# A change to a kernel

A Trainium2 kernel in raw Bass. Each change is traced through the code before it is run; then its result is given, and at the end why.

## The kernel

This version passes the check below. Parts that the changes do not touch are left out, as marked.

~~~python
from contextlib import ExitStack
import numpy as np
import concourse.bass as bass
import concourse.mybir as mybir
F32 = mybir.dt.float32
F32R = mybir.dt.float32r
BF16 = mybir.dt.bfloat16
I32 = mybir.dt.int32
U32 = mybir.dt.uint32
ALU = mybir.AluOpType
ACT = mybir.ActivationFunctionType
AX = mybir.AxisListType
P = 128
LN_EPS = 1e-5
TILE = 256
TP = TILE // P
CREDIT = 1000
# ... lines 18 to 26 left out
        self.book, self.name, self.n = book, name, n
# ... lines 28 to 38 left out
class Counter:
    def __init__(self, book, name, step, credit=CREDIT):
        self.book, self.name, self.step = book, name, step
# ... lines 42 to 46 left out
    def mark(self, instruction):
        instruction.then_inc(self.sem, self.step)
        self.count += self.step
        return Tick(self, self.count, self.book.loop)
class Queue:
    def __init__(self, book, name, engine):
        self.book, self.name, self.engine = book, name, engine
        self.counter = Counter(book, f"done_{name}", 1)
        self.seen = {}
    def wait(self, *ticks):
        for t in ticks:
            if t is None:
                continue
            loop, value = t.loop, t.value
            if loop is not None and not loop.open:
                value += (loop.n - 1) * loop.per(t.counter)
                loop = None
            key = (t.counter, loop)
            if self.seen.get(key, -1) >= value:
                continue
            self.seen[key] = value
            if loop is None:
                self.engine.wait_ge(t.counter.sem, value)
            else:
                self.engine.wait_ge(t.counter.sem, loop.index * loop.per(t.counter) + value)
    def done(self, instruction):
        return self.counter.mark(instruction)
class Book:
# ... lines 75 to 77 left out
        self.queues = [Queue(self, n, e) for n, e in (
            ("pe", nc.tensor), ("act", nc.scalar), ("dve", nc.vector), ("pool", nc.gpsimd), ("sp", nc.sync))]
        self.names = 0
    def dma(self, name, credit=CREDIT):
        return Counter(self, name, 16, credit)
# ... lines 83 to 94 left out
def bcast(ap, shape):
    return ap.to_broadcast(list(shape))
class Net:
    def __init__(self, nc, ctx, known, io):
        self.nc, self.ctx, self.io = nc, ctx, io
        self.book = Book(nc, ctx, known)
        self.PE, self.A, self.V, self.G, self.S = self.book.queues
        self.psum = ctx.enter_context(nc.psum_tensor("psum", [P, 8, 512], F32))
        self.scratch = None
    def note(self, key, tick):
        book = self.book
        book.events[book.loop.name][key] = tick
        book.found[("event", book.loop.name, key)] = (tick.counter.name, tick.value - tick.loop.start[tick.counter])
    def prev(self, key):
        book, loop = self.book, self.book.loop
        if ("event", loop.name, key) not in book.known:
            return None
        name, offset = book.known[("event", loop.name, key)]
        counter = next(c for c in book.counters if c.name == name)
        return Tick(counter, loop.start[counter] + offset - loop.per(counter), loop)
    def settle(self, *queues):
        ticks = [Tick(q.counter, q.counter.count) for q in self.book.queues]
        for q in queues or self.book.queues:
            q.wait(*ticks)
    def sb(self, name, shape, dt=F32, ctx=None):
        return (ctx or self.ctx).enter_context(self.nc.sbuf_tensor(name, shape, dt))
class Carry:
    def __init__(self, n, name):
        self.n, self.name, self.now = n, name, {}
    def get(self, key):
        if key in self.now:
            return self.now[key]
        if self.n.book.loop is not None:
            return self.n.prev(key)
        return self.n.book.events.get(self.name, {}).get(key)
    def put(self, key, tick):
        self.now[key] = tick
        if self.n.book.loop is not None:
            self.n.note(key, tick)
        return tick
# ... lines 135 to 143 left out
    nc, G = n.nc, n.G
    n.ident = n.sb("ident", [P, P])
# ... lines 146 to 148 left out
    n.before = n.sb("before", [P, P])
    n.eps = n.sb("eps", [P, 4])
# ... lines 151 to 155 left out
    def keep(t, pattern, base, mult, op=ALU.is_ge, fill=0.0):
# ... lines 157 to 170 left out
    for t, step, base in ((n.e_less, 1, -8), (n.steps, TILE, 0), (n.count, 1, 0)):
# ... lines 172 to 175 left out
HEADS, DH, HID, CHUNK = 4, 32, 64, 256
TPC = CHUNK // P
# ... lines 178 to 180 left out
def ttt_attention(n, x_all, y_all, stats, t_x):
    nc, io, PE, A, V, G, S, ps = n.nc, n.io, n.PE, n.A, n.V, n.G, n.S, n.psum
    NT = x_all.shape[1]
    NC = NT // TPC
    with ExitStack() as mem:
        sb = lambda name, shape, dt=F32: n.sb("t_" + name, shape, dt, mem)
        xT = sb("xT", [P, NT * P])
# ... lines 188 to 199 left out
        d_w = n.book.dma("ttt_weights")
        for dst, src in (
            (wraw[:, :, :], io["L0_attn_qkv_w"].rearrange("(a p) d -> p a d", p=P)),
            (lraw[:, :], io["L0_attn_lr_proj_w"]),
            (w02[:, 0], io["L0_attn_w0"].rearrange("h i d -> i h d")),
            (w02[:, 1], io["L0_attn_w2"].rearrange("h i d -> i h d")),
            (Wc[:, 2, :], io["L0_attn_w1"].rearrange("h o i -> (h o) i")),
            (nw[:, 0, :], io["L0_attn_q_norm_w"].rearrange("(a d) -> a d", a=1).to_broadcast([P, P])),
            (nw[:, 1, :], io["L0_attn_k_norm_w"].rearrange("(a d) -> a d", a=1).to_broadcast([P, P])),
# ... lines 209 to 214 stand in the diff
        nc.tensor.transpose(ps[:, 0, 384:396], lraw[:, :], n.ident[0:12, 0:12])
        for a in range(2):
            t = PE.done(nc.tensor.transpose(ps[:, 1, a * HID:(a + 1) * HID],
                                            w02[:, a].rearrange("i h d -> i (h d)"), n.ident[0:HID, 0:HID]))
        A.wait(t)
        A.done(nc.scalar.activation(wT[:, :], ps[:, 0, 0:384], ACT.Copy))
        t_wT = A.done(nc.scalar.activation(lwT[:, :], ps[:, 0, 384:396], ACT.Copy))
        V.wait(t, n.t_const)
        t_Wc = V.done(nc.vector.tensor_copy(Wc[:, 0:2, :], ps[:, 1, 0:2 * HID].rearrange("p (a i) -> p a i", a=2)))
        for k, (a, b, _) in enumerate(NS):
            n.t_aI = V.done(nc.vector.tensor_scalar(aI[:, k, :], n.ident[:, :], a / b, None, ALU.mult))
        V.wait(t_w)
# ... lines 227 to 229 left out
        NR = sb("NR", [P, 129])
        Wn = sb("Wn", [P, 3, HID])
        def row_norms(w, t_in, out, t_free):
            A.wait(t_in, t_free)
            t_sq = A.done(nc.scalar.activation(sqw[:, :, :], w[:, :, :], ACT.Square))
            PE.wait(t_sq, n.t_b3)
            t_s = PE.done(nc.tensor.matmul(ps[:, 3, 0:2 * HID], n.blocks[:, :], sqw[:, 0:2, :], start=True, stop=True))
            V.wait(t_sq)
            t_r = V.done(nc.vector.tensor_reduce(rs[:, 0:1], sqw[:, 2, :], AX.X, ALU.add))
            A.wait(t_s, t_r)
            t1 = A.done(nc.scalar.activation(out[:, 0:2 * HID], ps[:, 3, 0:2 * HID], ACT.Sqrt))
            return A.done(nc.scalar.activation(out[:, 128:129], rs[:, 0:1], ACT.Sqrt)), t1
        def blocks_of(m, t_w, *t_free):
            V.wait(t_w, *t_free)
            return V.done(nc.vector.tensor_tensor(WB[:, m, :, :], bcast(Wc[:, m, :].unsqueeze(1), [P, HEADS, HID]), n.mask4[:, :, :], ALU.mult))
        n.t_b3 = None
        V.wait(t_Wc)
        A.wait(t_w)
        t_N0, _ = row_norms(Wc, t_Wc, N0, None)
# ... lines 249 to 255 stand in the diff
        V.wait(k, t_lb)
        t_z = V.done(nc.vector.tensor_tensor(z[:, :].rearrange("p (a b) -> p a b", a=NT),
                                             ps[:, 2, 0:NT * 12].rearrange("p (a b) -> p a b", a=NT),
                                             bcast(lb[:, :].unsqueeze(1), [P, NT, 12]), ALU.add))
# ... lines 260 to 287 left out
        s2 = sb("s2", [P, 16])
        qTs, kTs, vTs = (sb(a, [P, CHUNK]) for a in ("qTs", "kTs", "vTs"))
# ... lines 290 to 296 stand in the diff
                lhs = xTs[:, t * P:(t + 1) * P]
                ev["p_qk"] = PE.done(nc.tensor.matmul(ps[:, 1, t * 256:(t + 1) * 256], lhs, wT[:, 0:256], start=True, stop=True))
                ev["used_xT"] = PE.done(nc.tensor.matmul(ps[:, 2, t * P:(t + 1) * P], lhs, wT[:, 256:384], start=True, stop=True))
            def weigh():
                k1, k2 = ev["p_qk"], ev["used_xT"]
                A.wait(k1, prev("s2"))
                ev["sq"] = A.done(nc.scalar.activation(sq[:, :, :].rearrange("p a b -> p (a b)"), ps[:, 1, :], ACT.Square))
                A.wait(k2, prev("turned"), prev("scaled"))
                ev["vv"] = A.done(nc.scalar.activation(vv[:, :, :].rearrange("p a b -> p (a b)"), ps[:, 2, 0:256], ACT.Copy))
                V.wait(ev["sq"], prev("turned"), prev("scaled"))
# ... lines 307 to 343 left out
            def transposes():
                PE.wait(ev["qk"], ev["vv"], *t_bank())
                for m in range(3):
                    for t in range(TPC):
                        src = vv[:, t, :] if m == 2 else qw[:, t, m * P:(m + 1) * P]
                        bank, at = ((0, 0), (0, 256), (2, 256))[m]
# ... lines 350 to 365 left out
        def prev(key):
            return n.prev(key) if n.book.loop is not None else n.book.events.get("scan", {}).get(key)
        def turn_w1():
            PE.wait(prev("WB2"), prev("y"))
            for g in range(2):
                t = PE.done(nc.tensor.transpose(ps[:, 7, g * P:(g + 1) * P],
                                                WB[:, 2, 2 * g:2 * g + 2, :].rearrange("p a b -> p (a b)"), n.ident[:, :]))
            return t
        def keep_w1(t):
            V.wait(t, prev("o"))
            return V.done(nc.vector.tensor_copy(W1T[:, :, :].rearrange("p a b -> p (a b)"), ps[:, 7, 0:256]))
        def forward_products(t_ready):
            PE.wait(prev("WB1"), t_ready, prev("X5"))
# ... lines 379 to 383 left out
            A.wait(t, prev("hq"))
# ... lines 385 to 388 left out
        def gate_job(t_q):
            G.wait(t_q, prev("o"))
# ... lines 391 to 393 left out
        def forward_output(t_h, t_w1t):
            PE.wait(t_h, t_w1t)
            for t in range(TPC):
                for g in range(2):
                    k = PE.done(nc.tensor.matmul(ps[:, 7, t * P:(t + 1) * P], hq[:, g * 256 + t * P:g * 256 + (t + 1) * P],
                                                 W1T[:, g, :], start=(g == 0), stop=(g == 1)))
            return k
        def residual(c, k):
            V.wait(k)
            yc = y_all[:, bass.ds(c * TPC, TPC), :]
            t_y = V.done(nc.vector.tensor_tensor(yc, ps[:, 7, 0:256].rearrange("p (a b) -> p a b", a=TPC),
                                                 x_all[:, bass.ds(c * TPC, TPC), :], ALU.add))
            V.wait(t_y)
            for t in range(TPC):
                t_st = V.done(nc.vector.bn_stats(stats[:, bass.ds(c * TPC + t, 1), :].rearrange("p a s -> p (a s)"),
                                                 y_all[:, bass.ds(c * TPC + t, 1), :].rearrange("p a d -> p (a d)")))
            return t_y, t_st
        def update(c):
# ... lines 412 to 415 left out
            PE.wait(prev("ready"))
            tk = [None] * 3
            for m, lhs in ((0, kTs), (1, kTs), (2, vTs)):
                PE.wait(prev(f"WB{m}"))
# ... lines 420 to 443 left out
            t_h = gate_job(t_qa)
            t_w1t = keep_w1(turn_w1())
            PE.wait(prev("X5"))
# ... lines 447 to 483 left out
            for it, (_, cb, cc) in enumerate(NS):
# ... lines 485 to 492 left out
                for m in range(3):
                    PE.wait(tAb[m])
                    tAA[m] = PE.done(nc.tensor.matmul(ps[:, 4 + m, P:2 * P], Ab[:, m, :], Ab[:, m, :], start=True, stop=True))
                    G.wait(tAb[m], prev("X5"))
# ... lines 497 to 513 left out
            t_Wn = V.done(nc.vector.scalar_tensor_tensor(Wn[:, :, :], ps[:, 4:7, 256:256 + HID], NS[-1][1], Wc[:, :, :], ALU.mult, ALU.add))
            n.note("X5", t_Wn)
            t_r, _ = row_norms(Wn, t_Wn, NR, None)
# ... lines 517 to 533 left out
            t_y, t_st = residual(c, k_o)
# ... lines 535 to 540 left out
            part()
        n.settle()
# ... lines 543 to 588 stand in the diff
    nc, V, G = n.nc, n.V, n.G
    NT, E = logits.shape[1:]
# ... lines 591 to 606 left out
def capacity(n, sb, logits, mx, hot, t_mx, t_hot, cap):
    nc, V, A, PE = n.nc, n.V, n.A, n.PE
    NT, E = hot.shape[1:]
    ps = n.psum
# ... lines 611 to 638 left out
    free = [None, None]
    for i in range(NT):
        s = i % 2
        V.wait(free[s])
# ... lines 643 to 655 left out
        free[s] = PE.done(k)
    V.wait(free[s], t_hot)
# ... lines 658 to 669 left out
def dispatch(n, sb, hot, t_hot, tiles, bank, slots, experts):
    nc, V, PE = n.nc, n.V, n.PE
    NT, E = hot.shape[1:]
    ps = n.psum
# ... lines 674 to 689 left out
    src, d = 0, 1
    while d < NT:
# ... lines 692 to 695 left out
        src, d = 1 - src, 2 * d
# ... lines 697 to 722 left out
    a = V.done(nc.vector.tensor_reduce(sl[:, :], pos[:, :, :], AX.X, ALU.add))
    V.wait(a)
    return V.done(nc.vector.tensor_copy(slots[:, :], sl[:, :])), t_te
def scatter(n, rows, x_all, slots, t_in, name):
    n.G.wait(*t_in)
    d = n.book.dma(name, 0)
# ... lines 729 to 747 stand in the diff
        self.x_rows, self.y_rows = (r.rearrange("(t p) d -> p t d", p=P) for r in (x_rows, y_rows))
        self.xt, self.xT, self.yT, self.yt = (sb("tile_" + a, [P, 2, TILE]) for a in ("x", "xT", "yT", "y"))
        self.bank_in, self.bank_out = bank_in, bank_out
        self.d_x = [n.book.dma(f"{name}_x{u}") for u in range(2)]
        self.d_y = [n.book.dma(f"{name}_y{u}") for u in range(2)]
    def load(self, t, u):
        n, c = self.n, self.c
        n.S.wait(c.get(f"in{u}"))
# ... lines 756 to 765 left out
    def turn_out(self, t, u):
# ... lines 767 to 775 left out
        n.S.wait(k)
        c.put(f"st{u}", self.d_y[u].mark(n.nc.sync.dma_start(
            self.y_rows[:, bass.ds(t * TP, TP), :], self.yt[:, u, :].rearrange("p (a d) -> p a d", a=TP))))
    def run(self, tiles, experts, prepare_up, prepare_down, up, down):
        def step(t, s, load=True, prep=True, out=True, dn=True):
# ... lines 781 to 802 left out
        step(0, 0, out=False, dn=False)
        step(1, 1, out=False)
        pairs = (tiles - 6) // 2
        self.c.loop(pairs, lambda i: [step(2 * i + 2 + u, u) for u in range(2)])
        for t in range(2 * pairs + 2, tiles + 2):
            if t < tiles:
                step(t, t % 2, t + 3 < tiles, t + 1 < tiles)
            else:
                self.turn_out(t - 2, t % 2)
# ... lines 812 to 818 stand in the diff
    NT = x_all.shape[1]
    cap = -(-NT * P * 5 // (4 * E))
# ... lines 821 to 840 stand in the diff
            nc.tensor.transpose(ps[:, 2, (c + 1) * E:(c + 2) * E], b1raw[:, c * P:(c + 1) * P], n.ident[0:E, 0:E])
        t = PE.done(nc.tensor.transpose(ps[:, 2, (FC + 1) * E:(FC + 2) * E], b2raw[:, :], n.ident[0:E, 0:E]))
        V.wait(t)
        t_rT = V.done(nc.vector.tensor_copy(rT[:, :], ps[:, 2, 0:E]))
# ... lines 845 to 851 stand in the diff
            t_xT = transpose_all(n, x_all, xT, t_x)
            PE.wait(t_b2)
            t_lg, logits = router(n, xT, rT[:, :], t_xT, 2)
            mx, hot, t_mx, t_hot = top_one(n, tb, logits, t_lg)
# ... lines 856 to 862 stand in the diff
        get, put = tl.c.get, tl.c.put
        S.wait(t_sc)
        V.wait(t_w, t_te)
        def prepare_up(e, u):
            V.wait(get(f"up{u}"))
            put(f"W1{u}", V.done(nc.vector.tensor_copy(W1s[:, u, :], W1[:, bass.ds(e * F, F)])))
# ... lines 869 to 874 left out
        def up(u):
            PE.wait(get(f"xT{u}"), get(f"W1{u}"), get(f"h{u}"))
            hp = ps[:, 2 * u:2 * u + 2, :].rearrange("p b t -> p (b t)")
            for c in range(FC):
                k = PE.done(nc.tensor.matmul(hp[:, c * TILE:(c + 1) * TILE], W1s[:, u, c * P:(c + 1) * P], tl.xT[:, u, :], start=True, stop=True))
                if c % 2:
                    A.wait(k, get(f"b1{u}"), get(f"dn{u}"))
                    for b in (c - 1, c):
                        r = A.done(nc.scalar.activation(h[:, u, b * TILE:(b + 1) * TILE], hp[:, b * TILE:(b + 1) * TILE], ACT.Relu,
                                                        bias=bs[:, u, b:b + 1]))
            put(f"up{u}", k)
            put(f"h{u}", r)
        def down(u):
            PE.wait(get(f"h{u}"), get(f"W2{u}"), get(f"yT{1 - u}"))
            for c in range(FC):
                k = nc.tensor.matmul(ps[:, 5, 0:TILE], W2s[:, u, c * P:(c + 1) * P], h[:, u, c * TILE:(c + 1) * TILE],
                                     start=(c == 0), stop=(c == FC - 1))
            put(f"dn{u}", PE.done(k))
# ... lines 893 to 903 stand in the diff
    D = 64
    QT = 512
    NU = T // QT
    pairs = io["L1_attn_Wq"].shape[1] // (2 * D)
    scale = 1.0 / float(np.sqrt(D))
    POOL = 704
    SLOT = ((0, 1), (2, 3))
    B_O, B_P, B_M = 4, 5, 6
# ... lines 912 to 919 stand in the diff
        Pb = sb("Pb", [P, 4, 2 * QT])
        acc = sb("acc", [P, 2, 2 * QT])
        Or = sb("Or", [P, 2, QT])
        On = sb("On", [P, QT])
        mx = sb("mx", [P, 2, 4, NU])
# ... lines 925 to 935 stand in the diff
            if n.book.loop is not None:
                return n.prev(key)
            return n.book.events.get("heads", {}).get(key)
        def put(key, tick):
            state[key] = tick
            if n.book.loop is not None:
# ... lines 942 to 958 stand in the diff
            k = PE.done(nc.tensor.matmul(ps[:, bank, :], Wk[:, par, h].rearrange("p a d -> p (a d)"), xT[:, at], start=True, stop=True))
            put(f"Wk{par}", k)
            A.wait(k, get(f"K{par}"))
            A.done(nc.scalar.activation(K1[:, par, h, at], ps[:, bank, :], ACT.Copy))
# ... lines 963 to 968 stand in the diff
            put(f"Kready{par}{h}", k)
        def values_job(par, qt, bank):
            PE.wait(get(f"dq{par}"), get(f"B{bank}"))
            for i in range(4):
                k = nc.tensor.matmul(ps[:, bank, i * P:(i + 1) * P], xT[:, (4 * qt + i) * P:(4 * qt + i + 1) * P], Wv[:, par, :], start=True, stop=True)
# ... lines 974 to 979 left out
        def queries_job(par, u, qt, h, bank):
            PE.wait(get(f"dq{par}"), get(f"B{bank}"))
# ... lines 982 to 987 left out
            k = A.done(nc.scalar.activation(full[D:P, :], ps[D:P, bank, :], ACT.Copy))
            put(f"B{bank}", k)
            G.wait(k, get("pool_last"))
            k = G.done(nc.gpsimd.tensor_tensor(M1[D:P, u, h, :], full[D:P, :], M1[D:P, u, h, :].bitcast(F32), ALU.subtract))
            put("full_read", put("pool_last", k))
# ... lines 993 to 999 stand in the diff
            put(f"mx{h}", V.done(nc.vector.tensor_reduce(mx[:, h, qc, quarter:quarter + 1], ps[:, bank, :], AX.X, ALU.max)))
            put(f"B{bank}", get(f"mx{h}"))
# ... lines 1002 to 1008 left out
        def row_job(u, h, bank):
            PE.wait(get(f"mx_read{h}"), get(f"B{bank}"))
            for qc in range(4):
                k = nc.tensor.matmul(ps[D:D + 1, bank, qc * P:(qc + 1) * P], nm[:, h, qc:qc + 1], n.ident[:, :], start=True, stop=True)
# ... lines 1013 to 1015 left out
            k = A.done(nc.scalar.activation(M2[D:D + 1, u, h, :], ps[D:D + 1, bank, :], ACT.Copy))
            put(f"B{bank}", k)
# ... lines 1018 to 1024 stand in the diff
                k = nc.tensor.matmul(ps[:, b[h], :], K2[0:D + 1, par, h, at], M2[0:D + 1, u, h, :], start=False, stop=True)
# ... lines 1026 to 1028 left out
            buf = step % 4
# ... lines 1030 to 1063 left out
        def sums_job(u, bank):
            PE.wait(get("addv"), get("addg"), get(f"B{bank}"))
# ... lines 1066 to 1068 left out
        def reciprocal_job(u, part, bank):
            at = slice(part * P, (part + 1) * P)
# ... lines 1071 to 1078 left out
        def output_job(par, qt, bank):
            PE.wait(get("On"), get(f"B{bank}"), get(f"do{par}"))
            k = PE.done(nc.tensor.matmul(ps[:, bank, :], Wo[:, par, :], On[:, :], start=True, stop=True))
            put("On_free", k)
            put(f"Wo{par}", k)
            yq = y_all[:, 4 * qt:4 * qt + 4, :]
            V.wait(k, get(f"y{qt}"))
# ... lines 1086 to 1100 stand in the diff
            for qt in range(NU):
                keys_job(0, qt, h, (6, 7, 0, 1)[qt])
        for k in range(8 * NU):
            max_job(0, 0, k, (2, 3, 6, 7)[k % 4])
            if k % 8 == 7:
                values_job(0, k // 8, 4 + k // 8 % 2)
# ... lines 1107 to 1115 stand in the diff
            units = 2 * NU
            for g in range(units):
                a, qt, u = g // NU, g % NU, g % 2
# ... lines 1119 to 1122 left out
                for kc in range(STEPS):
                    step = g * STEPS + kc
# ... lines 1125 to 1159 left out
                if qt == NU - 1:
                    put(f"K{a}", get(f"Klast{a}"))
                    if not last:
                        load_qkv(2 * i + a + 2, a)
                if qt == 0:
                    if not (last and a == 1):
# ... lines 1166 to 1174 stand in the diff
        state.clear()
        n.book.run("heads", pairs // 2 - 1, lambda i: (state.clear(), body(i, False)))
        state.clear()
        body(pairs // 2 - 1, True)
        sums_job(1, B_M + 1)
        for part in range(4):
# ... lines 1181 to 1199 stand in the diff
    FP, FL = FC * P, F - (FC - 1) * P
    NT = x_all.shape[1]
    tiles = n.tiles
    QT = 512
    with ExitStack() as mem:
        sb = lambda name, shape, dt=F32: n.sb("g_" + name, shape, dt, mem)
# ... lines 1206 to 1216 left out
        d_w = [n.book.dma(f"gated_weights{i}") for i in range(3)]
        S.wait(t_pad)
        full = (FC - 1) * P
        t_w = [None] * 3
        for part, dst, src in (
            (0, rT[:, :], io["L1_ffn_router_DE"]),
            (1, ws13[:, 0, 0:F], io["L1_ffn_ws1_DF"]), (1, ws13[:, 1, 0:F], io["L1_ffn_ws3_DF"]),
            (1, ws2[:, 0:FC - 1, :], io["L1_ffn_ws2_FD"][0:full, :].rearrange("(c p) d -> p c d", p=P)),
            (1, ws2[0:FL, FC - 1, :], io["L1_ffn_ws2_FD"][full:F, :]),
            (2, w13[:, :, 0, :], io["L1_ffn_w1_eDF"].rearrange("e p f -> p e f")),
            (2, w13[:, :, 1, :], io["L1_ffn_w3_eDF"].rearrange("e p f -> p e f")),
            (2, w2v[0:FL, :, FC - 1, :], io["L1_ffn_w2_eFD"][:, full:F, :].rearrange("e p d -> p e d")),
# ... lines 1229 to 1235 stand in the diff
            tb = lambda name, shape, dt=F32: n.sb("gr_" + name, shape, dt, tmp)
            gate = tb("gate", [P, NT])
            t_xT = transpose_all(n, x_all, xT, t_x)
            PE.wait(t_w[0])
            t_lg, logits = router(n, xT, rT[:, :], t_xT, 2)
# ... lines 1241 to 1244 left out
            t_xg = G.done(nc.gpsimd.tensor_tensor(xg[:, :, :], x_all[:, :, :], bcast(gate[:, :].unsqueeze(2), [P, NT, P]), ALU.mult))
            t_slots, t_te = dispatch(n, tb, hot, t_hot, tiles, 3, slots, experts)
            n.settle()
        t_sc = scatter(n, n.x_rows[1], xg, slots, (t_slots, t_xg, n.t_zero), "gated_scatter")
        sg = sb("sg", [P, FC, QT])
        hh = sb("hh", [P, FC, QT])
        def shared(i):
            PE.wait(n.prev("t"), n.prev("h"))
# ... lines 1253 to 1257 left out
            for c in range(FC):
                A.wait(ks[c], n.prev("h"))
# ... lines 1260 to 1263 left out
                V.wait(k, ks[FC + c], n.prev("down"))
                k = V.done(nc.vector.tensor_tensor(hh[:, c, :], ps[:, 3 + c, :], sg[:, c, :], ALU.mult))
            n.note("h", k)
            PE.wait(k, n.prev("y"))
# ... lines 1268 to 1273 left out
            at = bass.ds(i * 4, 4)
            n.note("y", V.done(nc.vector.tensor_tensor(y_all[:, at, :], ps[:, 6, :].rearrange("p (a d) -> p a d", a=4),
                                                       x_all[:, at, :], ALU.add)))
        PE.wait(t_w[1])
# ... lines 1278 to 1282 left out
        get, put = tl.c.get, tl.c.put
        S.wait(t_sc)
        V.wait(t_w[2], t_te)
# ... lines 1286 to 1291 left out
        def up(u):
            PE.wait(get(f"xT{u}"), get(f"w13{u}"), get("gated"))
            hp = ps[:, 0:6, :].rearrange("p b t -> p (b t)")
            at = [3 * u * 512 + b * TILE for b in range(6)]
# ... lines 1296 to 1305 left out
        def down(u):
# ... lines 1307 to 1309 left out
                                     start=(c == 0), stop=(c == FC - 1))
            put(f"dn{u}", PE.done(k))
# ... lines 1312 to 1318 stand in the diff
    with ExitStack() as ctx:
        n = Net(nc, ctx, known, io)
        NT = io["L0_attn_hidden_states"].shape[1] // P
        E = io["L0_ffn_W1"].shape[0]
        n.tiles = NT * P // TILE + E
        n.experts = E
        constants(n)
        x_all = n.sb("x_all", [P, NT, P])
        y_all = n.sb("y_all", [P, NT, P])
        stats = n.sb("stats", [P, NT, 6])
        n.mv = n.sb("mv", [P, NT, 2])
        n.sd = n.sb("sd", [P, NT])
        n.x_rows = [nc.dram_tensor(f"x_rows{i}", (n.tiles * TILE, P), F32, kind="Internal").ap() for i in range(2)]
        n.y_rows = [nc.dram_tensor(f"y_rows{i}", (n.tiles * TILE, P), F32, kind="Internal").ap() for i in range(2)]
# ... lines 1333 to 1341 left out
        src = io["L0_attn_hidden_states"] if not start else debug["x"]
        t_in = d_in.mark(nc.sync.dma_start(x_all[:, :, :], src.rearrange("b (t p) d -> p (b t) d", p=P)))
        n.V.wait(t_in)
        d = n.book.dma("dbg")
        def dump(name, src, t):
# ... lines 1347 to 1370 stand in the diff
        'L0_ffn_W2', 'L0_ffn_b2', 'L1_attn_Wq', 'L1_attn_Wk', 'L1_attn_Wv', 'L1_attn_Wo', 'L1_attn_bo',
        'L1_ffn_router_DE', 'L1_ffn_w1_eDF', 'L1_ffn_w3_eDF', 'L1_ffn_w2_eFD', 'L1_ffn_ws1_DF', 'L1_ffn_ws3_DF',
        'L1_ffn_ws2_FD']
def kernel(**inputs):
# ... lines 1375 to 1378 left out
    for _ in range(2):
        nc = _bacc.Bacc("TRN2", target_bir_lowering=False, num_devices=1)
        io = {name: nc.dram_tensor(f"in_{name}_dram", arrays[f"in_{name}_dram"].shape, F32, kind="ExternalInput").ap()
# ... lines 1382 to 1386 left out
~~~

## The check

Each version is built for the chip and then run in the instruction-level simulator with its race detector on. The run must end, and the outputs must be finite and agree with the reference within bounds. A version can fail by a data race, a semaphore race, a deadlock, NaN or inf, wrong values, a read of memory that it has not written, or a refusal by the build. The simulator fills memory that was never written with NaN and refuses most reads of bytes that still belong to an earlier tile.

## Change 1, to the kernel above

~~~diff
--- before.py
+++ after.py
@@ -209,6 +209,7 @@
             (lb[:, :], io["L0_attn_lr_proj_b"].rearrange("(a d) -> a d", a=1).to_broadcast([P, 12])),
         ):
             t_w = d_w.mark(nc.sync.dma_start(dst, src))
+        n.prefetch()
         PE.wait(t_w, n.t_const)
         for a in range(3):
             nc.tensor.transpose(ps[:, 0, a * P:(a + 1) * P], wraw[:, a, :], n.ident[:, :])
@@ -249,7 +250,7 @@
         V.wait(t_w)
         WB0 = {f"WB{m}": blocks_of(m, t_Wc) for m in range(3)}
         t_xT = transpose_all(n, x_all, xT, t_x, (4, 5, 6))
-        PE.wait(t_xT, t_wT)
+        PE.wait(*t_xT, t_wT)
         for i in range(NT):
             k = PE.done(nc.tensor.matmul(ps[:, 2, i * 12:(i + 1) * 12], xT[:, i * P:(i + 1) * P], lwT[:, :], start=True, stop=True))
         z, s_, w_, w2_, ac, lr = (sb(a, [P, NT * 12]) for a in ("z", "s_", "w_", "w2_", "ac", "lr"))
@@ -290,7 +291,7 @@
         k0s, k2s, v1s = (sb(f"{a}s", [P, TPC, P]) for a in ("k0", "k2", "v1"))
         def project(c, ev, prev, t_bank, t_used):
             def turn():
-                G.wait(prev("used_xT"), t_xT)
+                G.wait(prev("used_xT"), t_xT[-1])
                 ev["xTs"] = G.done(nc.gpsimd.tensor_copy(xTs[:, :], xT[:, bass.ds(c * CHUNK, CHUNK)]))
             def product(t):
                 PE.wait(ev["xTs"], t_wT, *t_bank())
@@ -543,46 +544,49 @@
         n.book.run("scan", NC - 1, update)
         t_q, t_qa = forward_products(prev("ready"))
         t_h = gate_job(t_qa)
-        return residual(NC - 1, forward_output(t_h, keep_w1(turn_w1())))[1]
-def row_stats(n, y_all, stats, t, eng_wait=True):
-    n.V.wait(t)
-    for i in range(y_all.shape[1]):
-        t = n.V.done(n.nc.vector.bn_stats(stats[:, i, :], y_all[:, i, :]))
-    return t
-def layer_norm(n, y_all, stats, t_stats, out):
+        t = residual(NC - 1, forward_output(t_h, keep_w1(turn_w1())))[1]
+        n.settle()
+        return lambda: [norm_group(n, g, y_all, stats, t, x_all, True) for g in range(NT // GROUP)]
+GROUP = 4
+def norm_group(n, g, y_all, stats, t, out, have_stats=False):
     nc, V, A = n.nc, n.V, n.A
-    NT = y_all.shape[1]
+    tiles = range(g * GROUP, (g + 1) * GROUP)
+    at = slice(g * GROUP, (g + 1) * GROUP)
     mv, sd = n.mv, n.sd
-    V.wait(t_stats)
-    for i in range(NT):
+    V.wait(t)
+    if not have_stats:
+        for i in tiles:
+            t = V.done(nc.vector.bn_stats(stats[:, i, :], y_all[:, i, :]))
+        V.wait(t)
+    for i in tiles:
         t = V.done(nc.vector.bn_aggr(mv[:, i, :], stats[:, i, :]))
     A.wait(t)
-    t = A.done(nc.scalar.activation(sd[:, :], mv[:, :, 1:2].rearrange("p a b -> p (a b)"), ACT.Sqrt, bias=n.eps[:, 1:2]))
+    t = A.done(nc.scalar.activation(sd[:, at], mv[:, at, 1:2].rearrange("p a b -> p (a b)"), ACT.Sqrt, bias=n.eps[:, 1:2]))
     V.wait(t)
-    t = V.done(nc.vector.reciprocal(sd[:, :], sd[:, :]))
+    t = V.done(nc.vector.reciprocal(sd[:, at], sd[:, at]))
     V.wait(t)
-    for i in range(NT):
-        t = V.done(nc.vector.tensor_scalar(out[:, i, :], y_all[:, i, :], mv[:, i, 0:1], sd[:, i:i + 1],
-                                           ALU.subtract, ALU.mult))
+    for i in tiles:
+        t = V.done(nc.vector.tensor_scalar(out[:, i, :], y_all[:, i, :], mv[:, i, 0:1], sd[:, i:i + 1], ALU.subtract, ALU.mult))
     return t
-def transpose_all(n, x_all, xT, t_x, banks=(0, 1)):
+def transpose_all(n, x_all, xT, t_x, banks=(0, 1), after=None):
     nc, PE, A = n.nc, n.PE, n.A
-    PE.wait(t_x)
     free = [None] * len(banks)
-    for g in range(x_all.shape[1] // 4):
+    ticks = []
+    for g in range(x_all.shape[1] // GROUP):
         k = g % len(banks)
-        PE.wait(free[k])
-        for i in range(4):
-            t = PE.done(nc.tensor.transpose(n.psum[:, banks[k], i * P:(i + 1) * P], x_all[:, 4 * g + i, :], n.ident[:, :]))
+        PE.wait(t_x[g], free[k])
+        for i in range(GROUP):
+            t = PE.done(nc.tensor.transpose(n.psum[:, banks[k], i * P:(i + 1) * P], x_all[:, GROUP * g + i, :], n.ident[:, :]))
         A.wait(t)
         free[k] = A.done(nc.scalar.activation(xT[:, g * 512:(g + 1) * 512], n.psum[:, banks[k], :], ACT.Copy))
-    return free[k]
+        ticks.append(free[k])
+    return ticks
 def router(n, xT, rT, t_in, bank):
     nc, PE = n.nc, n.PE
     E = rT.shape[1]
-    PE.wait(t_in)
     NT = xT.shape[1] // P
     for i in range(NT):
+        PE.wait(t_in[i // GROUP])
         t = PE.done(nc.tensor.matmul(n.psum[:, bank, i * E:(i + 1) * E], xT[:, i * P:(i + 1) * P], rT, start=True, stop=True))
     return t, n.psum[:, bank, 0:NT * E].rearrange("p (t e) -> p t e", e=E)
 def top_one(n, sb, logits, t_logits):
@@ -729,19 +733,19 @@
     for i in range(x_all.shape[1]):
         t = d.mark(n.nc.gpsimd.indirect_dma_start(rows, bass.IndirectOffsetOnAxis(slots[:, i:i + 1], 0), x_all[:, i, :], None))
     return t
-def gather_add(n, rows, got, slots, t_in, name, base, y_all, stats):
+def gather_norm(n, rows, got, slots, t_in, name, base, y_all, stats, out):
     n.G.wait(*t_in)
     NT = got.shape[1]
-    d = [n.book.dma(f"{name}{g}", 0) for g in range(NT // 4)]
-    ticks = [d[i // 4].mark(n.nc.gpsimd.indirect_dma_start(got[:, i, :], None, rows, bass.IndirectOffsetOnAxis(slots[:, i:i + 1], 0)))
+    d = [n.book.dma(f"{name}{g}", 0) for g in range(NT // GROUP)]
+    ticks = [d[i // GROUP].mark(n.nc.gpsimd.indirect_dma_start(got[:, i, :], None, rows, bass.IndirectOffsetOnAxis(slots[:, i:i + 1], 0)))
              for i in range(NT)]
-    for i in range(0, NT, 4):
-        n.V.wait(ticks[i + 3])
-        t = n.V.done(n.nc.vector.tensor_tensor(y_all[:, i:i + 4, :], base[:, i:i + 4, :], got[:, i:i + 4, :], ALU.add))
-        n.V.wait(t)
-        for k in range(4):
-            t = n.V.done(n.nc.vector.bn_stats(stats[:, i + k, :], y_all[:, i + k, :]))
-    return t
+    t_out = []
+    for g in range(NT // GROUP):
+        at = slice(g * GROUP, (g + 1) * GROUP)
+        n.V.wait(ticks[g * GROUP + GROUP - 1])
+        t = n.V.done(n.nc.vector.tensor_tensor(y_all[:, at, :], base[:, at, :], got[:, at, :], ALU.add))
+        t_out.append(norm_group(n, g, y_all, stats, t, out))
+    return t_out
 class Tiles:
     def __init__(self, n, sb, name, x_rows, y_rows, bank_in, bank_out):
         self.n, self.c = n, Carry(n, name)
@@ -812,7 +816,23 @@
                 if t == tiles:
                     down(1 - t % 2)
         return [self.c.get(f"st{u}") for u in range(2)]
-def relu_experts(n, x_all, y_all, stats, t_x):
+def relu_weights(n, mem):
+    io = n.io
+    E, _, F = io["L0_ffn_W1"].shape
+    n.relu_w = [n.sb("r_" + a, shape, F32, mem) for a, shape in (
+        ("W1", [P, E * F]), ("W2", [P, E * F]), ("b1raw", [E, F]), ("b2raw", [E, P]), ("rraw", [E, P]))]
+def relu_loads(n):
+    nc, io = n.nc, n.io
+    E = io["L0_ffn_W1"].shape[0]
+    W1, W2, b1raw, b2raw, rraw = n.relu_w
+    d_s, d_w = n.book.dma("relu_small"), n.book.dma("relu_weights")
+    for dst, src in ((rraw[:, :], io["L0_ffn_router_w"]), (b1raw[:, :], io["L0_ffn_b1"]), (b2raw[:, :], io["L0_ffn_b2"])):
+        t_s = d_s.mark(nc.sync.dma_start(dst, src))
+    for dst, src in ((W1[:, :].rearrange("p (e f) -> p e f", e=E), io["L0_ffn_W1"].rearrange("e p f -> p e f")),
+                     (W2[:, :].rearrange("p (g d) -> p g d", d=P), io["L0_ffn_W2"].rearrange("e (c p) d -> p (e c) d", p=P))):
+        t_w = d_w.mark(nc.sync.dma_start(dst, src))
+    n.relu_ready = t_s, t_w
+def relu_experts(n, x_all, y_all, stats, finish):
     nc, io, PE, A, V, G, S, ps = n.nc, n.io, n.PE, n.A, n.V, n.G, n.S, n.psum
     E, _, F = io["L0_ffn_W1"].shape
     FC = F // P
@@ -821,20 +841,12 @@
     tiles = n.tiles
     with ExitStack() as mem:
         sb = lambda name, shape, dt=F32: n.sb("r_" + name, shape, dt, mem)
-        W1 = sb("W1", [P, E * F])
-        W2 = sb("W2", [P, E * FC * P])
+        W1, W2, b1raw, b2raw, rraw = n.relu_w
+        t_s, t_w = n.relu_ready
+        t_x = finish()
         b1 = sb("b1", [P, E * FC])
-        b1raw = sb("b1raw", [E, F])
         b2 = sb("b2", [P, E])
-        b2raw = sb("b2raw", [E, P])
-        rraw = sb("rraw", [E, P])
         rT = sb("rT", [P, E])
-        d_s, d_w = n.book.dma("relu_small"), n.book.dma("relu_weights")
-        for dst, src in ((rraw[:, :], io["L0_ffn_router_w"]), (b1raw[:, :], io["L0_ffn_b1"]), (b2raw[:, :], io["L0_ffn_b2"])):
-            t_s = d_s.mark(nc.sync.dma_start(dst, src))
-        for dst, src in ((W1[:, :].rearrange("p (e f) -> p e f", e=E), io["L0_ffn_W1"].rearrange("e p f -> p e f")),
-                         (W2[:, :].rearrange("p (g d) -> p g d", d=P), io["L0_ffn_W2"].rearrange("e (c p) d -> p (e c) d", p=P))):
-            t_w = d_w.mark(nc.sync.dma_start(dst, src))
         PE.wait(t_s)
         nc.tensor.transpose(ps[:, 2, 0:E], rraw[:, :], n.ident[0:E, 0:E])
         for c in range(FC):
@@ -845,7 +857,7 @@
         t_b1 = V.done(nc.vector.tensor_copy(b1[:, :].rearrange("p (e c) -> p c e", c=FC),
                                             ps[:, 2, E:E + FC * E].rearrange("p (c e) -> p c e", c=FC)))
         t_b2 = V.done(nc.vector.tensor_copy(b2[:, :], ps[:, 2, (FC + 1) * E:(FC + 2) * E]))
-        slots, experts = sb("slots", [P, NT], U32), sb("experts", [1, tiles], I32)
+        slots, experts = n.slots, sb("experts", [1, tiles], I32)
         with ExitStack() as tmp:
             tb = lambda name, shape, dt=F32: n.sb("rr_" + name, shape, dt, tmp)
             xT = tb("xT", [P, NT * P])
@@ -856,7 +868,7 @@
             t_hot = capacity(n, tb, logits, mx, hot, t_mx, t_hot, cap)
             t_slots, t_te = dispatch(n, tb, hot, t_hot, tiles, 4, slots, experts)
             n.settle()
-        t_sc = scatter(n, n.x_rows[0], x_all, slots, (t_slots, t_x, n.t_zero), "relu_scatter")
+        t_sc = scatter(n, n.x_rows[0], x_all, slots, (t_slots, *t_x, n.t_zero), "relu_scatter")
         W1s, W2s, h = (sb(a, [P, 2, w]) for a, w in (("W1s", F), ("W2s", F), ("h", FC * TILE)))
         bs = sb("bs", [P, 2, FC + 1])
         tl = Tiles(n, sb, "relu_tiles", n.x_rows[0], n.y_rows[0], 4, 6)
@@ -893,11 +905,28 @@
             A.wait(get(f"dn{u}"), get(f"b2{u}"), get(f"out{u}"))
             put(f"yT{u}", A.done(nc.scalar.activation(tl.yT[:, u, :], ps[:, 5, 0:TILE], ACT.Identity, bias=bs[:, u, FC:FC + 1])))
         t_st = tl.run(tiles, experts, prepare_up, prepare_down, up, down)
-        got = sb("got", [P, NT, P])
-        t = gather_add(n, n.y_rows[0], got, slots, t_st, "relu_gather", x_all, y_all, stats)
         n.settle()
-        return t
-def softmax_attention(n, x_all, y_all, stats, t_x):
+        return lambda: gather_norm(n, n.y_rows[0], y_all, slots, t_st, "relu_gather", x_all, y_all, stats, x_all)
+def att_load_qkv(n, pair, par):
+    Wq, Wk, Wv, _, _ = n.att_w
+    cols = slice(pair * P, (pair + 1) * P) if isinstance(pair, int) else bass.ds(pair * P, P)
+    d = n.att_d[0][par]
+    for dst, name in ((Wq, "L1_attn_Wq"), (Wk, "L1_attn_Wk")):
+        for twice in range(2):
+            d.mark(n.nc.sync.dma_start(dst[:, par, :, twice, :], n.io[name][:, cols].rearrange("p (h d) -> p h d", h=2)))
+    return d.mark(n.nc.sync.dma_start(Wv[:, par, :], n.io["L1_attn_Wv"][:, cols]))
+def att_load_o(n, pair, par):
+    rows = slice(pair * P, (pair + 1) * P) if isinstance(pair, int) else bass.ds(pair * P, P)
+    return n.att_d[1][par].mark(n.nc.sync.dma_start(n.att_w[3][:, par, :], n.io["L1_attn_Wo"][rows, :]))
+def attention_weights(n):
+    D = 64
+    n.att_w = (*(n.sb(f"att_{a}", [P, 2, 2, 2, D]) for a in ("Wq", "Wk")),
+               *(n.sb(f"att_{a}", [P, 2, P]) for a in ("Wv", "Wo")), n.sb("att_b", [P, 1]))
+    n.att_d = [[n.book.dma(f"att_{a}{u}") for u in range(2)] for a in ("w", "wo")]
+def attention_loads(n):
+    n.t_bo = n.book.dma("att_bo").mark(n.nc.sync.dma_start(n.att_w[4][:, :], n.io["L1_attn_bo"].rearrange("(d a) -> d a", a=1)))
+    n.att_ready = {"dq0": att_load_qkv(n, 0, 0), "dq1": att_load_qkv(n, 1, 1), "do0": att_load_o(n, 0, 0), "do1": att_load_o(n, 0, 1)}
+def softmax_attention(n, x_all, y_all, stats, finish):
     nc, io, PE, A, V, G, S, ps = n.nc, n.io, n.PE, n.A, n.V, n.G, n.S, n.psum
     NT = x_all.shape[1]
     T = NT * P
@@ -912,8 +941,7 @@
     with ExitStack() as mem:
         sb = lambda name, shape, dt=F32: n.sb("a_" + name, shape, dt, mem)
         xT = sb("xT", [P, T])
-        Wq, Wk = (sb(a, [P, 2, 2, 2, D]) for a in ("Wq", "Wk"))
-        Wv, Wo = (sb(a, [P, 2, P]) for a in ("Wv", "Wo"))
+        Wq, Wk, Wv, Wo, bo = n.att_w
         K1, K2 = (sb(a, [P, 2, 2, T], F32R) for a in ("K1", "K2"))
         M1, M2 = (sb(a, [P, 2, 2, QT], F32R) for a in ("M1", "M2"))
         Vb = sb("Vb", [P, 2, NT, P])
@@ -925,11 +953,8 @@
         nm = sb("nm", [P, 2, 4])
         rec = sb("rec", [P, QT])
         full = sb("full", [P, QT])
-        bo = sb("bo", [P, 1])
-        d_q = [n.book.dma(f"att_w{u}") for u in range(2)]
-        d_o = [n.book.dma(f"att_wo{u}") for u in range(2)]
-        d_b = n.book.dma("att_bo")
-        state = {}
+        d_q, d_o = n.att_d
+        state = dict(n.att_ready)
         def get(key):
             if key in state:
                 return state[key]
@@ -942,17 +967,11 @@
                 n.note(key, tick)
             return tick
         def load_qkv(pair, par):
-            cols = slice(pair * P, (pair + 1) * P) if isinstance(pair, int) else bass.ds(pair * P, P)
             S.wait(get(f"Wq{par}"), get(f"Wk{par}"), get(f"Wv{par}"))
-            for dst, name in ((Wq, "L1_attn_Wq"), (Wk, "L1_attn_Wk")):
-                for twice in range(2):
-                    d_q[par].mark(nc.sync.dma_start(dst[:, par, :, twice, :],
-                                                    io[name][:, cols].rearrange("p (h d) -> p h d", h=2)))
-            put(f"dq{par}", d_q[par].mark(nc.sync.dma_start(Wv[:, par, :], io["L1_attn_Wv"][:, cols])))
+            put(f"dq{par}", att_load_qkv(n, pair, par))
         def load_o(pair, par):
-            rows = slice(pair * P, (pair + 1) * P) if isinstance(pair, int) else bass.ds(pair * P, P)
             S.wait(get(f"Wo{par}"))
-            put(f"do{par}", d_o[par].mark(nc.sync.dma_start(Wo[:, par, :], io["L1_attn_Wo"][rows, :])))
+            put(f"do{par}", att_load_o(n, pair, par))
         def keys_job(par, qt, h, bank):
             at = slice(qt * QT, (qt + 1) * QT)
             PE.wait(get(f"dq{par}"), get(f"B{bank}"))
@@ -963,6 +982,7 @@
             A.wait(get("full_read"))
             k = A.done(nc.scalar.activation(full[0:D, :], ps[0:D, bank, :], ACT.Copy))
             put(f"B{bank}", k)
+            put(f"Khigh{par}{h}", k)
             G.wait(k, get(f"K{par}"), get("pool_last"))
             k = G.done(nc.gpsimd.tensor_tensor(K2[0:D, par, h, at], full[0:D, :], K1[0:D, par, h, at].bitcast(F32), ALU.subtract))
             put("full_read", put("pool_last", k))
@@ -993,7 +1013,7 @@
             put(f"Q{u}{h}", k)
         def max_job(par, u, k, bank):
             h, qc, quarter = k // 16, (k % 16) // 4, k % 4
-            PE.wait(get(f"Q{u}{h}"), get(f"Kready{par}{h}"), get(f"B{bank}"))
+            PE.wait(get(f"Q{u}{h}"), get(f"Khigh{par}{h}"), get(f"B{bank}"))
             t = PE.done(nc.tensor.matmul(ps[:, bank, :], M1[:, u, h, qc * P:(qc + 1) * P],
                                          K1[:, par, h, quarter * QT:(quarter + 1) * QT], start=True, stop=True))
             V.wait(t, get(f"mx_read{h}"))
@@ -1018,7 +1038,7 @@
             put(f"M2ready{u}{h}", k)
         def scores(step, par, u, kc):
             b = SLOT[step % 2]
-            PE.wait(get(f"slot{step % 2}"), get(f"M2ready{u}0"), get(f"M2ready{u}1"), get(f"Kready{par}1"))
+            PE.wait(get(f"slot{step % 2}"), get(f"M2ready{u}0"), get(f"M2ready{u}1"), get(f"Kready{par}0"), get(f"Kready{par}1"))
             for h in range(2):
                 at = slice(kc * P, (kc + 1) * P)
                 nc.tensor.matmul(ps[:, b[h], :], K1[:, par, h, at], M1[:, u, h, :], start=True, stop=False)
@@ -1086,15 +1106,12 @@
             k = V.done(nc.vector.tensor_tensor(yq, ps[:, bank, :].rearrange("p (a d) -> p a d", a=4), yq, ALU.add))
             put(f"B{bank}", k)
             put(f"y{qt}", k)
-        t_b = d_b.mark(nc.sync.dma_start(bo[:, :], io["L1_attn_bo"].rearrange("(d a) -> d a", a=1)))
-        load_qkv(0, 0)
-        load_qkv(1, 1)
-        load_o(0, 0)
-        t_one = G.done(nc.gpsimd.memset(K2[D:D + 1, :, :, :].bitcast(F32), 1.0))
-        A.wait(t_b, t_x)
-        t_y = A.done(nc.scalar.activation(y_all[:, :, :], bcast(bo[:, :].unsqueeze(2), [P, NT, P]), ACT.Copy))
+        t_one = V.done(nc.vector.memset(K2[D:D + 1, :, :, :].bitcast(F32), 1.0))
+        t_x = finish()
+        V.wait(n.t_bo, *t_x)
+        V.done(nc.vector.tensor_copy(y_all[:, :, :], bcast(bo[:, :].unsqueeze(2), [P, NT, P])))
         t_xT = transpose_all(n, x_all, xT, t_x, (0, 1, 2, 3))
-        PE.wait(t_xT)
+        PE.wait(*t_xT)
         for h in range(2):
             queries_job(0, 0, 0, h, 4 + h)
         for h in range(2):
@@ -1107,9 +1124,6 @@
             if k == 20:
                 max_row_job(0, 0, 0)
         max_row_job(0, 1, 1)
-        n.settle()
-        ready = dict(state)
-        state.clear()
         STEPS = NT
         MAX_AT = [(kc, point) for kc in range(3, 14) for point in range(3)]
         def body(i, last):
@@ -1166,9 +1180,7 @@
                         load_o(2 * i + a + 1, 1 - a)
         V.done(nc.vector.memset(acc[:, 1, :], 1.0))
         V.done(nc.vector.memset(Or[:, 1, :], 0.0))
-        S.wait(ready["dq0"])
-        k = d_o[1].mark(nc.sync.dma_start(Wo[:, 1, :], io["L1_attn_Wo"][0:P, :]))
-        PE.wait(k)
+        PE.wait(get("do1"))
         n.settle()
         scores(0, 0, 0, 0)
         n.settle()
@@ -1181,19 +1193,22 @@
             reciprocal_job(1, part, B_M + 1)
         normalise_job(1)
         output_job(1, NU - 1, B_P)
-        for qt in range(NU):
-            PE.wait(get(f"y{qt}"))
-            for i in range(4):
-                k = PE.done(nc.tensor.transpose(ps[:, qt, i * P:(i + 1) * P], y_all[:, 4 * qt + i, :], n.ident[:, :]))
-            at = slice(4 * qt, 4 * qt + 4)
-            V.wait(k)
-            t = V.done(nc.vector.tensor_tensor(y_all[:, at, :], ps[:, qt, :].rearrange("p (a d) -> p a d", a=4), x_all[:, at, :], ALU.add))
-            V.wait(t)
-            for i in range(4 * qt, 4 * qt + 4):
-                t = V.done(nc.vector.bn_stats(stats[:, i, :], y_all[:, i, :]))
+        ready = [get(f"y{qt}") for qt in range(NU)]
         n.settle()
-        return t
-def gated_experts(n, x_all, y_all, stats, t_x):
+        return lambda: attention_norm(n, x_all, y_all, stats, ready)
+def attention_norm(n, x_all, y_all, stats, ready):
+    nc, PE, V, ps = n.nc, n.PE, n.V, n.psum
+    t_out = []
+    for qt, t_y in enumerate(ready):
+        PE.wait(t_y)
+        for i in range(GROUP):
+            k = PE.done(nc.tensor.transpose(ps[:, qt, i * P:(i + 1) * P], y_all[:, GROUP * qt + i, :], n.ident[:, :]))
+        at = slice(GROUP * qt, GROUP * qt + GROUP)
+        V.wait(k)
+        t = V.done(nc.vector.tensor_tensor(y_all[:, at, :], ps[:, qt, :].rearrange("p (a d) -> p a d", a=GROUP), x_all[:, at, :], ALU.add))
+        t_out.append(norm_group(n, qt, y_all, stats, t, x_all))
+    return t_out
+def gated_experts(n, x_all, y_all, stats, finish):
     nc, io, PE, A, V, G, S, ps = n.nc, n.io, n.PE, n.A, n.V, n.G, n.S, n.psum
     E, _, F = io["L1_ffn_w1_eDF"].shape
     FC = -(-F // P)
@@ -1229,7 +1244,8 @@
             *((2, w2v[:, :, c, :], io["L1_ffn_w2_eFD"][:, c * P:(c + 1) * P, :].rearrange("e p d -> p e d")) for c in range(FC - 1)),
         ):
             t_w[part] = d_w[part].mark(nc.sync.dma_start(dst, src))
-        slots, experts = sb("slots", [P, NT], U32), sb("experts", [1, tiles], I32)
+        t_x = finish()
+        slots, experts = n.slots, sb("experts", [1, tiles], I32)
         xT = sb("xT", [P, NT * P])
         xg = sb("xg", [P, NT, P])
         with ExitStack() as tmp:
@@ -1312,7 +1328,7 @@
             A.wait(get(f"dn{u}"), get(f"out{u}"))
             put(f"yT{u}", A.done(nc.scalar.activation(tl.yT[:, u, :], ps[:, 7, 0:TILE], ACT.Copy)))
         t_st = tl.run(tiles, experts, prepare_up, prepare_down, up, down)
-        t = gather_add(n, n.y_rows[1], xg, slots, (*t_st, t_sc), "gated_gather", y_all, y_all, stats)
+        t = gather_norm(n, n.y_rows[1], xg, slots, (*t_st, t_sc), "gated_gather", y_all, y_all, stats, x_all)
         n.settle()
         return t
 def program(nc, known, io, out, debug=None, start=0):
@@ -1347,24 +1363,28 @@
             if debug and name in debug:
                 n.S.wait(t)
                 n.S.wait(d.mark(nc.sync.dma_start(debug[name].rearrange("(t p) d -> p t d", p=P), src[:, :, :])))
-        if start < 1:
-            t = ttt_attention(n, x_all, y_all, stats, t_in)
-            dump("y1", y_all, t)
-            t_in = layer_norm(n, y_all, stats, t, x_all)
-            dump("x1", x_all, t_in)
-        n.settle()
-        if start < 2:
-            t = relu_experts(n, x_all, y_all, stats, t_in)
-            t_in = layer_norm(n, y_all, stats, t, x_all)
-            dump("x2", x_all, t_in)
+        n.slots = n.sb("slots", [P, NT], U32)
+        attention_weights(n)
+        n.prefetch = lambda: (relu_loads(n), attention_loads(n))
+        groups = range(NT // GROUP)
+        finish = lambda: [t_in for _ in groups]
+        with ExitStack() as relu_mem:
+            relu_weights(n, relu_mem)
+            if start < 1:
+                finish = ttt_attention(n, x_all, y_all, stats, finish())
+            else:
+                n.prefetch()
+            if start < 2:
+                finish = relu_experts(n, x_all, y_all, stats, finish)
         if start < 3:
-            t = softmax_attention(n, x_all, y_all, stats, t_in)
-            t_in = layer_norm(n, y_all, stats, t, x_all)
-            dump("x3", x_all, t_in)
-        t = gated_experts(n, x_all, y_all, stats, t_in)
-        t_in = layer_norm(n, y_all, stats, t, x_all)
-        n.S.wait(t_in, n.t_zero)
-        n.S.wait(d.mark(nc.sync.dma_start(out.rearrange("b (t p) d -> p (b t) d", p=P), x_all[:, :, :])))
+            finish = softmax_attention(n, x_all, y_all, stats, finish)
+        t = gated_experts(n, x_all, y_all, stats, finish)
+        d_out = n.book.dma("out")
+        for g in groups:
+            n.S.wait(t[g], n.t_zero)
+            t_out = d_out.mark(nc.sync.dma_start(out.rearrange("b (g a p) d -> g p (b a) d", p=P, a=GROUP)[g],
+                                                 x_all[:, g * GROUP:(g + 1) * GROUP, :]))
+        n.S.wait(t_out)
         return n.book.found
 _INS = ['L0_attn_hidden_states', 'L0_attn_qkv_w', 'L0_attn_q_norm_w', 'L0_attn_k_norm_w', 'L0_attn_lr_proj_w',
         'L0_attn_lr_proj_b', 'L0_attn_w0', 'L0_attn_w1', 'L0_attn_w2', 'L0_ffn_router_w', 'L0_ffn_W1', 'L0_ffn_b1',
~~~

### Trace

1. The hunks in order.
- `ttt_attention`: adds `n.prefetch()` after the ttt weight DMAs; `t_xT` becomes a list, used as `*t_xT` and `t_xT[-1]`.
- `ttt_attention` end: settles and returns a lambda. `norm_group` normalises four tiles at a time (`mv`, `sd`, `stats`, `x_all`).
- `transpose_all`, `router`: per-group ticks.
- `gather_norm`: replaces `gather_add` plus `layer_norm`.
- `relu_experts`: weights and loads move to `relu_weights`/`relu_loads`; `slots` becomes `n.slots`; `got` becomes `y_all`; the gather is deferred past `n.settle()`.
- Softmax attention: weights move to `n.att_w`; the `Khigh` key is added; the K2 ones memset moves from G to V; `y_all` is filled by V; a settle is removed; `do1` is preloaded; the final transposes are deferred.
- `gated_experts`: `finish()` runs after the weight DMAs are issued. `program`: new stacks and grouped output DMAs.

2. Prefetch. `relu_loads` and `attention_loads` write `n.relu_w` and `n.att_w`, both allocated before `ttt_attention` opens its own stack. Nobody earlier holds those bytes. The SP queue issues without waiting, and readers use `t_s`, `t_w`, `n.t_bo` and `dq/do`. Each counter is waited at its full count: five copies give 80 for `att_w0`, one gives 16 for `att_wo0`. `PE.wait(t_s)` and `V.wait(t_w, t_te)` precede the reads. Closed.

3. `norm_group`, g = 0, 1, 3: slices 0:4, 4:8, 12:16. NT is 16: keys jobs index `(6, 7, 0, 1)[qt]`, so NU = 4 and T = 2048. V writes `mv`, A waits `t` and writes `sd[:, at]`, V waits and inverts it in place, V waits again, then `tensor_scalar` writes `out`. Is `stats` complete when `have_stats` is true? The returned tick is the last `bn_stats`, and a settle follows it. Every same-engine read after write has its wait. Closed.

4. `transpose_all`: group g waits `t_x[g]` and `free[k]`. Its ACT ticks are returned in order, and `router` waits `t_in[i // 4]`. In `gated_experts`, `attention_norm` fills PSUM banks 0 to 3 and V reads them; `transpose_all` then writes banks 0 and 1. Bank 1 is written after `t_x[1]`, which follows the V read of bank 1. Router bank 2 comes after PE has waited `t_x[3]`. Closed.

5. `gather_norm` with `got = y_all`: the indirect DMA writes `y_all[:, i, :]`, V waits that group's fourth tick (64 on the group's own counter), and the add is elementwise in place. `x_all` is read as base, then overwritten by the norm after waits on V's own ticks. Slots live in `n.slots`, outside the relu stack. The data path closes.

6. `Khigh`. `keys_job` issues ACT into `K1`, then ACT into `full[0:D, :]`, whose tick becomes `Khigh`. The ScalarE queue is strict FIFO according to the Trainium skill's PSUM page, and the tick counts both increments on one counter. `max_job` reads only `M1` and `K1`. `K2` is read in `scores`, which now waits `Kready{par}0` and `Kready{par}1`. G's read of `K1` therefore still precedes the scores of that pair. Loop trip 0 uses `prev`, at or below the settled start count; later trips use the previous trip's offset; the last body uses the closed loop's final value. Closed.

7. Dummy and first loads. `do0` at trip 0: start + 16 − 16 = start, meaning the preload must have landed. `dq1`: start + 80 − 80. `PE.wait(get("do1"))` still finds the key, because the clear before it was removed. `state.clear()` follows `scores(0, 0, 0, 0)`. The removed settle is covered by the `n.settle()` before `scores`. The `acc` and `Or` memsets touch buffers with no earlier access by the printed prologue. Closed.

8. Deferral and freed memory. At the end of `relu_experts`: `t_st = tl.run(...)`, `n.settle()`, `return lambda: gather_norm(...)`. Are the tile stores complete when the stack closes? `turn_out` does `n.S.wait(k)` and then marks `self.d_y[u]` on `dma_start(self.y_rows..., self.yt[:, u, :])`. `settle` builds its ticks from `q.counter` for the five queues only, and `d_y` is not among them. For `t = tiles` and `t = tiles + 1` the run issues the two last stores, and nothing after them waits `st0` or `st1` until `n.G.wait(*t_in)` inside the lambda. Formerly `gather_add` made G wait `t_st`, then V, before the settle and before the stack closed. Now the two stores may still be reading `tile_y` when the stack closes.

9. Who writes those bytes before `finish()`? In `softmax_attention`: `t_one = V.done(nc.vector.memset(K2[D:D + 1, :, :, :].bitcast(F32), 1.0))`, then `t_x = finish()`. V has waited only on queue counters. The memset covers partition 64 of all of K2, and `tile_y` spans 128 partitions, partition 64 included. The DMA page says that completion is known only from the full semaphore increment.

10. Do the byte ranges meet? Take an allocator that reuses freed space from the same base; `relu_mem` and the attention stack both start after `n.att_w`.
- Attention: xT 2048·4 = 8192; K1 2·2·2048·4 = 32768; K2 therefore runs from 40960 to 73728.
- Relu: `hp` spans two banks, 1024 fp32, so FC·256 ≤ 1024, and pairs of c make FC even; FC = 4 (F = 512) fills it. E is not printed; the base −8 for `n.e_less` suggests 8. W1 and W2 are 16384 each, b1raw 2048, b2raw 512, rraw 512: 35840. Then b1 128, b2 32, rT 32, experts 64: 36096. W1s and W2s are 4096 each, h 8192, bs 40: about 52520. Tile x, xT and yT are 2048 each, so `tile_y` sits near 58.7K to 60.7K.
- That lies inside K2. With F = 512, E = 4 also lands inside (about 42K); E = 16 would fall beyond, and FC = 2 with E = 8 would fall below. The allocator lines and E are not shown, so the overlap is likely but not proved.

11. The same question at the other boundaries. At the end of ttt, the printed DMAs are loads whose ticks readers waited on. At the end of attention, the last Wq and Wo loads go to persistent buffers and are consumed. `gated_experts` issues weight DMAs before `finish()`, but `attention_norm` touches only PSUM and persistent buffers. The final gather runs inside the gated stack with `t_st` waited. These close.

12. Remaining operands. A V memset on SBUF through an F32 view is legal. V copying the `bo` broadcast waits `n.t_bo` and `t_x`, which follow the last reads of `y_all`. The output view `[g]` has shape p, 4, 128, matching `x_all[:, g*4:(g+1)*4, :]`, and b is 1. Attention's printed buffers come to about 141 KB plus 6 KB of moved weights and 16 KB for `x_all` and `y_all`, well under the limit.

13. Weighing. The only open fault is the memset of K2 row 64 on V against the last two relu tile stores, which read `tile_y` from freed SBUF. No semaphore orders them, because the wait on `t_st` moved into `finish()`, after the memset. A race detector reports that whatever the timing, provided the addresses overlap as summed. A data race is the forecast; a pass needs a different E or F, or a different allocation.

Verdict before the run: it fails with a data race (chance of passing: 24 in 100).

### Result

The version failed with a data race.

~~~text
RaceCondition: Single-core race (core 0)
WRITE(a_K2) without proper synchronization with prior op READ(r_tile_y) that updates relu_tiles_y0 to 1128, but this WRITE only waited on relu_tiles_y0 >= 1112. The prior op is SDMA packets on HWDGE queue of SP (qSPDynamicHW) engines 0,1,2,3,4,5,6,7,8,9,10,11,12,13,14,15 (#57 on engine 0).
Prior Instruction I-2664 :  SP DMACopy wait:S[done_act]>=1450 out=[dt.float32@y_rows0_set+458752:[[128, 128], [16384, 2], [1, 128]]] in=[dt.float32@r_tile_y_set:[[512, 128], [128, 2], [1, 128]]] queue=qSPDynamicHW mode=Copy oob_is_err=True cce_op=AluOpType.bypass single_packet=False ant_dge_precooked=True  update:S[relu_tiles_y0]+=16
Current Instruction I-2693 : DVE Memset wait:S[done_dve]>=1720 out=[dt.float32@a_K2_set+524288:[[8192, 1], [1, 8192]]] mode=Const constant=1065353216  update:S[done_dve]++1
~~~

## Trying a fix

Steps 8 to 10 found it: DVE memset I-2693 of `a_K2` had waited `relu_tiles_y0` only to 1112; store I-2664 from `r_tile_y` raises it to 1128. Every queue must wait both `t_st` ticks before relu memory is reused; `n.settle()` ignores DMA counters.

~~~diff
--- before.py
+++ after.py
@@ -907,4 +907,6 @@
         t_st = tl.run(tiles, experts, prepare_up, prepare_down, up, down)
         n.settle()
+        for q in n.book.queues:
+            q.wait(*t_st)
         return lambda: gather_norm(n, n.y_rows[0], y_all, slots, t_st, "relu_gather", x_all, y_all, stats, x_all)
 def att_load_qkv(n, pair, par):
~~~

The five queues wait for the final counts of `relu_tiles_y0` and `relu_tiles_y1` before anything touches the reused bytes, so the memset follows both stores. No engine work lies between those stores and the waits that they could need, so no deadlock appears. The gather stays deferred and no space is added. The remaining risk is a second fault behind this race, such as `Khigh` or the deferred norm in left-out lines; that keeps the chance below certainty. Chance of passing: 85 in 100.

The patched version passed the check.

The run confirms the order that the waits on `t_st` supply; the patched version was not run on a chip. The patch cures the race and keeps the deferred gather. "Every queue must wait" is too strong: the memset needs V's wait alone, so the waits of PE, A and S are extra order. Placing the memset after `finish()` would likely serve too.

## Why change 1 failed

An engine may rewrite bytes of a closed stack only when its write is ordered after the completion of every DMA that reads them, shown here by the two stores' full semaphore increments. The rule rests on the code and on the Trainium skill's DMA page. Before the change, `gather_add` made G wait for the stores, and V waited on the gathers, all before the stack closed. On a chip a store still reading could carry 1.0 into expert rows.

The trace in hindsight. The forecast was right, and for the real cause; steps 8 and 9 decided it. Step 9 is too wide in one phrase, "V has waited only on queue counters": V also waited on load counters such as that of `t_w`, and the message has this write ordered after `relu_tiles_y0 >= 1112`, one store short of 1128. The finding stands. Step 10 recounts: K2 from 40960 to 73728, `tile_y` near 58.7K to 60.7K; it rested on a guessed E, a guessed F and an unseen allocator. The reported store is of tile 14, since 458752 / (256·128) = 14. As one of the last pair it allows 15 or 16 tiles, so E is 7 or 8, which agrees with the guess of 8, and the reported pair shows the overlap. The patched version runs the other changed places unaltered, so the closings in steps 2 to 7, 11 and 12 meet no objection in the simulator, though no run tested one of them alone.

To carry over. When a change moves a consumer past the end of a memory scope, check whether that consumer held the only wait on DMAs still reading the scope's buffers, and whether the barrier left behind counts DMA semaphores or only engine counters.
